# A change to a kernel

A Trainium2 kernel in raw Bass. Each change is traced through the code before it is run; then its result is given, and at the end why.

## The inputs

From the reference program:

~~~python
kernel_name = 'mk_cond_resid_d4_seqx_r4_4c448d'
~~~

The reference program's inputs, by name, type and shape:

~~~text
x: float32 [4, 512, 256]
itok_B_0_8: int32 [4]
itok_B_0_7: int32 [4]
itok_B_0_2: int32 [4]
L0_cond_W1: float32 [10, 256, 64]
L0_cond_b1: float32 [10, 64]
L0_cond_W2: float32 [10, 64, 256]
L0_cond_b2: float32 [10, 256]
L0_cond_gamma: float32 [10, 256]
L0_cond_beta: float32 [10, 256]
L1_cond_weight: float32 [8, 256, 256]
L1_cond_bias: float32 [8, 256]
L2_cond_expert_wi: float32 [4, 256, 1024]
L2_cond_expert_wo: float32 [4, 1024, 256]
L2_cond_share_wi: float32 [3, 256, 1024]
L2_cond_share_wo: float32 [3, 1024, 256]
L2_cond_gate_vecs: float32 [3, 4]
L2_cond_gate_w1: float32 [1024, 256]
L2_cond_gate_w2: float32 [256, 4]
L3_cond_W1: float32 [256, 64]
L3_cond_b1: float32 [64]
L3_cond_v: float32 [64]
~~~

## The kernel

This version passes the check below. Parts that the changes do not touch are left out, as marked.

~~~python
from contextlib import ExitStack
import concourse.bass as bass
from concourse import mybir
ALU = mybir.AluOpType
ACT = mybir.ActivationFunctionType
AX = mybir.AxisListType
F32 = mybir.dt.float32
F32R = mybir.dt.float32r
BF16 = mybir.dt.bfloat16
I32 = mybir.dt.int32
P = 128
NEG = -1e30
# ... lines 13 to 15 left out
    def __init__(self, sem, names, first=0):
        self.sem, self.names, self.first = sem, names.split(), first
    def at(self, i, name):
        return i * len(self.names) + (self.names.index(name) + 1 - self.first * len(self.names))
# ... lines 20 to 25 left out
):
    B, S, D = x.shape
    KD = D // P
    R = S // P
    A = L0_W1.shape[2]
    F = L2_share_wi.shape[2]
    CH = F // P
    NETS = 2 + L2_share_wi.shape[0]
    NG = NETS - 1
    SLOTS = NETS * CH
    PAIRS = SLOTS // 2
# ... lines 37 to 50 left out
    NET_AT = (2, 0, 1, 3, 4)
# ... lines 52 to 54 left out
    GATE_OF = (1, 0, 2, 3)
    GROUP_BANKS = ((1, 0), (2, 0), (1, 0), (2, 0))
    LATE_TSUM = SLOTS - CH
    HS = S // 2
    HALF0_END = SLOTS - CH // 2 - 1
    END_BASE, END_GATE = SLOTS // 2 + 2, HALF0_END + 2
    WARM_XT, WARM_SUBJ = 6, 3
    with ExitStack() as ctx:
        def sb(name, shape, dt=F32):
            return ctx.enter_context(nc.sbuf_tensor(name, shape, dt))
        def psum(name, shape):
            return ctx.enter_context(nc.psum_tensor(name, shape, F32))
        def sem(name):
            return ctx.enter_context(nc.semaphore(name))
# ... lines 69 to 71 left out
        ones = sb("ones", [P, P])
# ... lines 73 to 82 left out
        type_bc_i = sb("type_bc_i", [P, B], I32)
        type_bc = sb("type_bc", [P, B])
# ... lines 85 to 88 left out
        onehot = sb("onehot", [P, B, NT])
        pick = sb("pick", [P, B, NT])
        mix_done = sb("mix_done", [P, 1])
        NPAR = 6 + R
        par = sb("par", [P, B * NPAR])
        gate_w1 = sb("gate_w1", [P, NG * KD, D])
        gate_w2 = sb("gate_w2", [P, KD, NG])
# ... lines 96 to 142 left out
        hid_hi = sb("hid_hi", [P, HB, S], F32R)
        hid_lo = sb("hid_lo", [P, HB, S], F32R)
        netT = sb("netT", [P, NG, KD, S])
        x3T = sb("x3T", [P, KD, S])
        gate_acc = sb("gate_acc", [P, D])
        gate_acc_hi = sb("gate_acc_hi", [P, D], F32R)
# ... lines 149 to 154 stand in the diff
        gate_rec = sb("gate_rec", [P, 1])
        gates = sb("gates", [P, NG])
        attT = sb("attT", [A, S])
        att_split = sb("att_split", [2 * A, S], F32R)
        score_col = sb("score_col", [P, R])
        prefix_max = sb("prefix_max", [P, S + 1])
# ... lines 161 to 186 left out
        gate_w2_rows = values_end[:, 0:NG, 0:D]
        GATE_COPIES = P.bit_length() - 1
        assert NG <= R
# ... lines 190 to 201 left out
        BK = 32
        x_blocks, xT = next_x2T, x1T
        subj_blocks, subj_wT = subj_w, norm[:, 0:KD]
        row_blocks = netT[:, NG - 1].rearrange("p k s -> p (k s)")
        ps_hid = psum("ps_hid", [P, HB, S])
        ps_net = psum("ps_net", [P, 3, S])
        ps_side = psum("ps_side", [P, 2, S])
        types_in, small_in, gate_in = sem("types_in"), sem("small_in"), sem("gate_in")
# ... lines 210 to 214 left out
        zeros_ready, const_ready, const_step, rel_ready, att_w_ready = (
            sem("zeros_ready"), sem("const_ready"), sem("const_step"), sem("rel_ready"), sem("att_w_ready"))
        par_step, par_exp_done, mix_ready = sem("par_step"), sem("par_exp_done"), sem("mix_ready")
        x2_hi_ready, x2_lo_ready = sem("x2_hi_ready"), sem("x2_lo_ready")
        w_hi_ready, w_lo_ready, end_wo_lo_ready = sem("w_hi_ready"), sem("w_lo_ready"), sem("end_wo_lo_ready")
        first_wi_hi, first_wi_lo = sem("first_wi_hi"), sem("first_wi_lo")
# ... lines 221 to 226 stand in the diff
        a_act = Steps(sem("a_act"), "xhi0 xhi1 hid_below hid_up subj_w_hi x1hi0 x1hi1", 1)
        a_dve = Steps(sem("a_dve"), "w1_hi xT0 xT1 xlo0 xlo1 w2_hi w2_up b2_hi b2_lo subj_wT hid_sum hid_hi hid_lo subj_w_lo sum0 sum1 stats sums mean var_eps "
                                    "norm xb0 xb1 x1T0 x1T1 x1lo0 x1lo1 x2T0 x2T1", 1)
        a_pool = Steps(sem("a_pool"), "w1_lo w2_lo rstd", 1)
        p_pe = Steps(sem("p_pe"), "xT0 xT1 hid0 adapt0 adapt1 hid1 adapt2 adapt3 subj_wT normT0 normT1 y0 y1")
        p_act = Steps(sem("p_act"), "xT0 xT1 hid0 xb0 hid1 xb1 norm0 subj_wT norm1")
        p_dve = Steps(sem("p_dve"), "stats0 sum1 stats1 aggr0 var_eps0 stats2 norm0 sum3 stats3 aggr1 var_eps1 x1T00 x1T01 norm1 x1T10 x1T11")
        p_pool = Steps(sem("p_pool"), "rstd0 shift0 rstd1 shift1")
        gate_sum = Steps(sem("gate_added"), "g0k0 g0k1 g1k0 g1k1 g2k0 g2k1 g3k0 g3k1")
# ... lines 236 to 241 left out
        e_act = Steps(sem("e_act"), "last0 gate_h gate_exp gated0 gated1 att0 att1 rows0 rows1 score_col edge wgt0 wgt_hi0 exp0 tsum wgt1 wgt_hi1 exp1 late2 late3")
        e_dve = Steps(sem("e_dve"), "mask gate_max gate_rec gates comb0 comb1 comb2 comb3 mid last10 last11 ones prefix0 prefix1 suffix "
# ... lines 244 to 247 left out
        def c_steps(i, final):
            return (e_pe, e_act, e_dve, 0) if final else (c_pe, c_act, c_dve, i)
        def score_banks(final):
            return (ps_side[:, 0, HS:S], ps_side[:, 1, 0:HS]) if final else (ps_side[:, 1],)
        def tsum_bank(final):
            return ps_net[0:3 * G, 0, 0:VW] if final else ps_side[:, 0, 0:D]
        def tile_cols(t):
            return slice(t * P, (t + 1) * P)
        def pair_to_split(q, last):
            if last and q >= SLOTS - CH - 1:
                return PAIRS - 2 + q - (SLOTS - CH - 1) if q <= SLOTS - CH else None
            return q // 2 + AHEAD - 1 if q % 2 == 0 else None
        def split_by_vector(b, p):
            return b == B - 1 and p >= PAIRS - 2
        def second_slots(q, last):
            if last and q >= SLOTS - CH // 2:
                return (q - 2, q - 1) if q == SLOTS - CH // 2 else (q - 1,)
            own = (q - LAG,) if q >= LAG else ()
            return own + (tuple(range(SLOTS - LAG, SLOTS)) if q == SLOTS - 1 else ())
        def ring(b, q):
            return (b * SLOTS + q) % HB
        def rows_half(h):
            return slice(h * HS, (h + 1) * HS)
        def chunks(q, last):
            if not (last and q >= SLOTS - CH):
                return [(q // 2, q % 2, slice(0, S), slice(0, S))]
            pair, rows = PAIRS - CH // 2 + q % (CH // 2), rows_half(int(q > HALF0_END))
            return [(pair, 0, rows, rows_half(0)), (pair, 1, rows, rows_half(1))]
        LATE = B - 2
# ... lines 277 to 281 left out
        def out_bank(t, mode):
            if mode == "late":
                return (ps_net[:, 2], ps_net[:, 1], ps_hid[:, 0], ps_hid[:, 1])[t][:, 0:VW]
            if mode == "final":
                return (ps_hid[:, 2], ps_side[:, 0], ps_side[:, 1], ps_net[:, 0])[t][:, 0:VW]
            return ps_side[:, t % 2, 0:VW]
        def adapted_bank(r):
            return (ps_net[:, 0], ps_net[:, 1], ps_hid[:, 0], ps_hid[:, 1])[r][:, 0:D]
        def side_by_side(weights):
            return weights[:, :, 0:A], weights[:, :, A:2 * A]
        def set_bias_row(v, dve, here, done):
            one = slice(ONE_HI, ONE_HI + 1)
# ... lines 294 to 300 left out
        def _(sp):
            lang_row, subj_row, type_row = (a.rearrange("(o b) -> o b", o=1) for a in (lang_id, subj_id, type_id))
            def load_blocks(dst, src, sem):
                for k in range(KD):
                    for a in range(P // BK):
                        cols, part = slice(k * P + a * BK, k * P + (a + 1) * BK), slice(a * BK, (a + 1) * BK)
                        sp.dma_start(dst[part, k].rearrange("p (c e) -> p c e", e=BK),
                                     src[:, :, cols].rearrange("o (c j) e -> j (o c) e", j=BK)).then_inc(sem, 16)
            def place_rows(i):
                sp.wait_ge(c_dve.sem, c_dve.at(i, "row_blocks"))
                for a in range(P // BK):
                    for c in range(P // BK):
                        src = row_blocks[a * BK:(a + 1) * BK].rearrange("p (n s) -> p n s", s=P)[:, :, c * BK:(c + 1) * BK]
                        dst = x3_rows[c * BK:(c + 1) * BK].rearrange("p r (k d) -> p (r k) d", d=P)[:, :, a * BK:(a + 1) * BK]
                        sp.dma_start(dst, src).then_inc(rows_in, 16)
# ... lines 316 to 335 left out
            def load_resident():
                sp.dma_start(type_bc_i[:], type_id.rearrange("(o b) -> o b", o=1).to_broadcast([P, B])).then_inc(types_in, 16)
                sp.dma_start(gate_vecs[:], L2_gate_vecs.rearrange("(o t) e -> o (t e)", o=1).to_broadcast([P, NT * NE])).then_inc(small_in, 16)
                with nc.allow_non_contiguous_dma(reason="two vectors, one element to a partition"):
                    sp.dma_start(att_b[:], L3_b1.rearrange("(a o) -> a o", o=1)).then_inc(small_in, 16)
                    for part in (slice(0, A), slice(A, P)):
                        sp.dma_start(att_v[part], L3_v.rearrange("(a o) -> a o", o=1)).then_inc(small_in, 16)
                sp.dma_start(att_w[:], L3_W1.rearrange("(k p) a -> p k a", p=P)).then_inc(small_in, 16)
                sp.dma_start(gate_w2[:], L2_gate_w2.rearrange("(k p) g -> p k g", p=P)).then_inc(gate_in, 16)
            def load_gate():
                with nc.allow_non_contiguous_dma(reason="a small matrix, element by element into one row"):
                    for g in range(NG):
                        sp.dma_start(gate_w2_rows[0:1, g], L2_gate_w2[:, g:g + 1].rearrange("(o d) g -> o (d g)", o=1)).then_inc(gate_row_in, 16)
                sp.dma_start(gate_w1[:], L2_gate_w1.rearrange("(c p) d -> p c d", p=P)).then_inc(gate_in, 16)
            def load_half(b, h, kind):
# ... lines 351 to 353 left out
                cols = slice(part * (F // 2), (part + 1) * (F // 2))
                if net < 2:
                    e = bass.ds(kind + net, 1)
                    wi, wo = L2_expert_wi[e, :, cols], L2_expert_wo[e, cols]
                else:
                    wi, wo = L2_share_wi[net - 2:net - 1, :, cols], L2_share_wo[net - 2:net - 1, cols]
                sp.dma_start(raw_wi[:, slot], wi.rearrange("o (k p) f -> p (o k) f", p=P)).then_inc(raw_in[slot], 16)
                sp.dma_start(raw_wo[:, slot], wo.rearrange("o (c p) d -> p (o c) d", p=P)).then_inc(raw_in[slot], 16)
            def store(i, half):
                sp.wait_ge(c_dve.sem, c_dve.at(i, f"out{2 * half + 1}"))
                store_rows(sp, i, slice(2 * half, 2 * half + 2), out_rows)
            def batch(b, first, last):
                kind = None
                for h in range(HALVES):
# ... lines 368 to 379 left out
                    if first and 2 <= h < 2 + GATE_COPIES:
# ... lines 381 to 383 left out
                        else:
                            sp.wait_ge(gate_row_in, 16 * NG)
# ... lines 386 to 405 left out
            for t in (2, 3):
                sp.wait_ge(e_dve.sem, e_dve.at(0, f"out{t}"))
                store_rows(sp, B - 1, slice(t, t + 1), out_rows)
            sp.wait_ge(out_stored, 32 * B + 16)
        @block.tensor
        def _(pe):
            mm = nc.tensor.matmul
            def product(dst, pairs, before_lo=None, before_last_hi=None):
                for t, (lh, ll, rh, _) in enumerate(pairs):
                    if before_last_hi and t == len(pairs) - 1:
                        pe.wait_ge(*before_last_hi)
                    mm(dst, ll, rh, start=(t == 0), stop=False)
                    mm(dst, lh, rh, start=False, stop=False)
                if before_lo:
                    pe.wait_ge(*before_lo)
                for t, (lh, _, _, rl) in enumerate(pairs):
                    last = mm(dst, lh, rl, start=False, stop=(t == len(pairs) - 1))
                return last
            def product_both(dst, weights, before_lo):
                for k in range(KD):
                    mm(dst, weights[:, k], opT_hi[:, k], start=(k == 0), stop=False)
                pe.wait_ge(*before_lo)
                for k in range(KD):
                    last = mm(dst, weights[:, k], opT_lo[:, k], start=False, stop=(k == KD - 1))
# ... lines 430 to 436 left out
            def transpose_subj(bank):
                for k in range(KD):
                    for o in range(KD):
                        c = k * D + o * P
                        last = nc.tensor.transpose(bank[:, c:c + P], subj_w[:, o, k * P:(k + 1) * P], ident[:])
                        if k == o:
                            last = mm(bank[:, c:c + P], ident[:], ident[:], start=False, stop=True, skip_group_check=True)
                return last
            def adapt_half(bank, h):
                for r in (2 * h, 2 * h + 1):
                    c = slice((r % 2) * D, (r % 2 + 1) * D)
                    rows = slice(r * P, (r + 1) * P)
# ... lines 449 to 451 left out
            def stage_a(slot, i, after_c):
                if slot == A_SLOT["hid"]:
# ... lines 454 to 458 left out
                    product_both(ps_side[:, 0], w1_st, (a_dve.sem, a_dve.at(i, "xlo1"))).then_inc(a_pe.sem, 1)
                if slot == A_SLOT["adapt"]:
                    for t in range(2):
# ... lines 462 to 467 left out
                        adapt_half(ps_side[:, t], t).then_inc(a_pe.sem, 1)
                if 0 <= slot - A_SLOT["y"] < KD:
                    o = slot - A_SLOT["y"]
                    pe.wait_ge(a_act.sem, a_act.at(i, "x1hi0"))
                    product(ps_side[:, o], [(subj_wT_hi[:, k, o * P:(o + 1) * P], subj_wT_lo[:, k, o * P:(o + 1) * P],
                                             opT_hi[:, k], opT_lo[:, k]) for k in range(KD)],
                            (a_dve.sem, a_dve.at(i, "x1lo1")), (a_act.sem, a_act.at(i, "x1hi1"))).then_inc(a_pe.sem, 1)
            def prologue():
# ... lines 476 to 479 left out
                for h in range(2):
                    pe.wait_ge(x0_in[h], 16)
                    transpose_half(ps_side[:, h], x_rows, h).then_inc(p_pe.sem, 1)
# ... lines 483 to 487 left out
                transpose_subj(ps_net[:, 2]).then_inc(p_pe.sem, 1)
# ... lines 489 to 516 left out
            def normalised_rows(h):
# ... lines 518 to 520 left out
                transpose_half(ps_side[:, h], norm, h).then_inc(p_pe.sem, 1)
            def x2_part(h, o):
                for k in range(KD):
                    if o == 0:
                        pe.wait_ge(p_dve.sem, p_dve.at(0, f"x1T{h}{k}"))
                    last = mm(ps_net[:, h, o * HS:(o + 1) * HS], first_subj_wT[:, k, o * P:(o + 1) * P], x1T[:, k, rows_half(h)],
                              start=(o == 0 and k == 0), stop=(k == KD - 1), skip_group_check=True)
                return last
            def row_product(q, h):
                c, dst, rows = slice(q * P, (q + 1) * P), ps_hid[:, ring(0, q), rows_half(h)], rows_half(h)
                pe.wait_ge(first_wi_lo, 1)
                pe.wait_ge(x2_hi_ready, h + 1)
                for k in range(KD):
                    mm(dst, wi_lo[:, 0, k, c], x2T_hi[:, k, rows], start=(k == 0), stop=False)
                    mm(dst, wi_hi[:, 0, k, c], x2T_hi[:, k, rows], start=False, stop=False)
                pe.wait_ge(x2_lo_ready, h + 1)
                for k in range(KD):
                    last = mm(dst, wi_hi[:, 0, k, c], x2T_lo[:, k, rows], start=False, stop=(k == KD - 1))
                return last
            def keep_warm(n, bank):
                for _ in range(n):
                    mm(bank, zeros[:, 0:P], zeros[:], start=True, stop=True)
            def gate_row():
                mm(ps_side[:, 0, 0:D], ones_r[:], gate_acc_hi[:], start=True, stop=False)
# ... lines 545 to 555 stand in the diff
                    last = mm(ps_side[:, 1, 0:NG], gate_h[:, o], gate_w2[:, o], start=(o == 0), stop=(o == KD - 1))
                return last
            def transpose_rows(t, bank):
                for r in (2 * t, 2 * t + 1):
                    for k in range(KD):
                        c = (r % 2) * D + k * P
                        last = nc.tensor.transpose(bank[:, c:c + P], x3T[:, k, r * P:(r + 1) * P], ident[:])
                return last
            def stage_c(slot, i):
# ... lines 565 to 569 left out
                if slot == C_SLOT["att"]:
                    pe.wait_ge(att_w_ready, 2)
                    pe.wait_ge(c_act.sem, c_act.at(i, "x3hi1"))
                    product_both(ps_side[:, 0], att_w_st, (c_dve.sem, c_dve.at(i, "x3lo1"))).then_inc(c_pe.sem, 1)
                attention(slot, i, False)
            def normalised(slot, i):
                if 0 <= slot - A_SLOT["normT"] < KD:
                    k = slot - A_SLOT["normT"]
                    pe.wait_ge(a_dve.sem, a_dve.at(i, "norm"))
                    for r in range(R):
                        last = nc.tensor.transpose(ps_side[:, k, r * P:(r + 1) * P], norm[:, r, k * P:(k + 1) * P], ident[:])
# ... lines 581 to 598 left out
            def pooled(tiles, i, mode):
# ... lines 600 to 603 left out
                    mm(out_bank(t, mode), prob_hi[:, tile_cols(t)], val_hi[:, t], start=True, stop=False)
                    mm(out_bank(t, mode), prob_hi[:, tile_cols(t)], val_lo[:, t], start=False, stop=False)
                for t in tiles:
                    mm(out_bank(t, mode), prob_lo[:, tile_cols(t)], val_hi[:, t], start=False, stop=False)
                pe.wait_ge(c_dve.sem, c_dve.at(i, "wgt_lo"))
                for t in tiles:
# ... lines 610 to 619 stand in the diff
                    gate_scores().then_inc(e_pe.sem, 1)
            def last_attention():
                rows = score_banks(True)
                for h in range(2):
                    for k in range(KD):
                        pe.wait_ge(e_dve.sem, e_dve.at(0, f"last1{k}" if h else "comb3"))
                        last = mm(ps_hid[0:A, h, 0:HS], att_w[:, k], x3T[:, k, rows_half(h)], start=(k == 0), stop=(k == KD - 1))
                    last.then_inc(e_pe.sem, 1)
                for h in range(2):
                    pe.wait_ge(e_act.sem, e_act.at(0, f"att{h}"))
# ... lines 630 to 636 left out
                pe.wait_ge(e_act.sem, e_act.at(0, "rows1"))
                pooled((2, 3), LATE, "late")
                pe.wait_ge(e_dve.sem, e_dve.at(0, "ones"))
                pe.wait_ge(e_act.sem, e_act.at(0, "edge"))
# ... lines 641 to 645 left out
            def last_pooled(half):
                tiles = (2 * half, 2 * half + 1)
                pe.wait_ge(e_act.sem, e_act.at(0, f"exp{half}"))
# ... lines 649 to 656 left out
            def first_product(b, q, first, halved):
# ... lines 658 to 663 left out
                if not (first and q < HB):
                    pe.wait_ge(hid_lo_ready, b * SLOTS + q - HB + 1)
                for t, (pair, n, rows, cols) in enumerate(tiles):
                    w, c = pair % RING, slice(n * P, (n + 1) * P)
                    dst = ps_hid[:, ring(b, q), cols]
                    for k in range(KD):
                        if q == 0:
                            pe.wait_ge(x2_hi_ready, KD * b + k + 1)
                        mm(dst, wi_lo[:, w, k, c], x2T_hi[:, k, rows], start=(k == 0), stop=False)
                        mm(dst, wi_hi[:, w, k, c], x2T_hi[:, k, rows], start=False, stop=False)
                    for k in range(KD):
                        if q == 0:
                            pe.wait_ge(x2_lo_ready, KD * b + k + 1)
                        last = mm(dst, wi_hi[:, w, k, c], x2T_lo[:, k, rows], start=False, stop=(k == KD - 1))
                last.then_inc(hid_done, 1)
            def bank_free(b, net, k):
                if k == 1 and (net > 0 or b > 0):
                    by, i, name = evac_act, (b if net > 0 else b - 1), f"g{(net - 1) % NG}"
                elif k == 0 and (net >= 2 or b > 0):
                    by, i, name = evac_dve, (b if net >= 2 else b - 1), f"g{(net - 2) % NG}"
# ... lines 684 to 686 left out
            def second_product_halved(b, q):
                net, tiles, c = NG - 1, chunks(q, True), q % (CH // 2)
                w, half = tiles[0][0] % RING, int(q > HALF0_END)
                if c == 0:
                    bank_free(b, net, half)
                def term(wo, hid, n, k, start=False, stop=False):
                    return mm(ps_net[:, GROUP_BANKS[net][half], k * HS:(k + 1) * HS], wo[:, w, n, k * P:(k + 1) * P], hid[:, ring(b, q), tiles[n][3]],
                              start=start, stop=stop, skip_group_check=True)
                pe.wait_ge(hid_hi_ready, b * SLOTS + q + 1)
# ... lines 696 to 701 left out
                pe.wait_ge(hid_lo_ready, b * SLOTS + q + 1)
# ... lines 703 to 705 left out
                last.then_inc(net_chunk_done, 1)
            def second_product(b, q, first, halved):
                if halved and q >= SLOTS - CH:
# ... lines 709 to 711 left out
                pe.wait_ge(hid_hi_ready, b * SLOTS + q + 1)
                w = (q // 2) % RING
                for k in range(KD):
                    if opens:
                        bank_free(b, net, k)
                    cols, dst = slice(k * P, (k + 1) * P), ps_net[:, GROUP_BANKS[net][k]]
                    mm(dst, wo_hi[:, w, q % 2, cols], hid_hi[:, slot], start=opens, stop=False)
                    mm(dst, wo_lo[:, w, q % 2, cols], hid_hi[:, slot], start=False, stop=False)
                pe.wait_ge(hid_lo_ready, b * SLOTS + q + 1)
                for k in range(KD):
                    cols, dst = slice(k * P, (k + 1) * P), ps_net[:, GROUP_BANKS[net][k]]
                    last = mm(dst, wo_hi[:, w, q % 2, cols], hid_lo[:, slot], start=False, stop=closes)
                last.then_inc(net_chunk_done, 1)
            def batch(b, first, last):
                for q in range(SLOTS):
# ... lines 727 to 731 left out
                    if last and q == END_GATE:
# ... lines 733 to 739 left out
                    if last and q == END_GATE:
                        last_gates(q + 1)
                if last:
                    second_product(b, SLOTS - 1, first, last)
            prologue()
            batch(0, True, False)
            for b in range(1, B - 1):
                batch(b, False, False)
            batch(B - 1, False, True)
            last_attention()
        @block.scalar
        def _(act):
            fn = nc.scalar.activation
            def stage_a(slot, i, after_c):
# ... lines 754 to 759 left out
                if slot == A_SLOT["hid"]:
                    act.wait_ge(a_pe.sem, a_pe.at(i, "hid"))
                    fn(hT[0:A], ps_side[A:P, 0], ACT.Copy).then_inc(a_act.sem, 1)
# ... lines 763 to 772 left out
            def stage_c(slot, i):
# ... lines 774 to 780 left out
                if slot == C_SLOT["att"]:
                    act.wait_ge(c_pe.sem, c_pe.at(i, "att"))
                    fn(attT[:], ps_side[A:P, 0], ACT.Copy).then_inc(c_act.sem, 1)
# ... lines 784 to 805 left out
            def edge_exp(dve_s, act_s, n, dst, src):
                act.wait_ge(dve_s.sem, dve_s.at(n, "below"))
                fn(dst, src, ACT.Exp).then_inc(act_s.sem, 1)
# ... lines 809 to 812 left out
            def tile_sums_copy(pe_s, act_s, n, dst, final):
                act.wait_ge(pe_s.sem, pe_s.at(n, "tsum"))
                fn(dst, tsum_bank(final), ACT.Copy).then_inc(act_s.sem, 1)
            def gate_hidden():
                act.wait_ge(e_pe.sem, e_pe.at(0, "gate_h"))
                for o in range(KD):
                    last = fn(gate_h[:, o], ps_side[:, 0, o:o + 1].to_broadcast([P, P]), ACT.Relu)
                last.then_inc(e_act.sem, 1)
            def gated(n):
                half = netT[:, n, :, rows_half(1)]
                act.wait_ge(e_dve.sem, e_dve.at(0, "gates"))
                fn(half, half, ACT.Copy, scale=gates[:, GATE_OF[n]:GATE_OF[n] + 1]).then_inc(e_act.sem, 1)
            def last_gates(slot):
                if slot == END_GATE - 1:
                    act.wait_ge(net_chunk_done, (B - 1) * SLOTS + HALF0_END + 1)
                    fn(netT[:, NG - 1, :, 0:HS], ps_net[:, GROUP_BANKS[NG - 1][0]].rearrange("p (k s) -> p k s", k=KD), ACT.Copy).then_inc(e_act.sem, 1)
                    gate_hidden()
                if slot == END_GATE:
                    act.wait_ge(e_dve.sem, e_dve.at(0, "gate_max"))
                    fn(gate_e[:], ps_side[:, 1, 0:NG], ACT.Exp, bias=neg_gmax[:], accum_out=gate_den[:]).then_inc(e_act.sem, 1)
                if slot == END_GATE + 1:
                    gated(1)
            def last_rows():
                for h in range(2):
                    act.wait_ge(e_pe.sem, e_pe.at(0, f"att{h}"))
                    fn(attT[:, rows_half(h)], ps_hid[0:A, h, 0:HS], ACT.Tanh, bias=att_b[:]).then_inc(e_act.sem, 1)
                for h in range(2):
                    act.wait_ge(e_pe.sem, e_pe.at(0, f"rows{h}"))
                    fn(last_values[:, 2 * h:2 * h + 2, 0:D], ps_hid[:, h].rearrange("p (r d) -> p r d", d=D), ACT.Copy).then_inc(e_act.sem, 1)
                act.wait_ge(e_pe.sem, e_pe.at(0, "score_col"))
                fn(score_col[:], ps_hid[:, 2, 0:R], ACT.Copy).then_inc(e_act.sem, 1)
            def late_out():
                act.wait_ge(e_dve.sem, e_dve.at(0, "late_rden1"))
                for t in (2, 3):
                    fn(norm[:, t], out_bank(t, "late")[:, 0:D], ACT.Copy, scale=rden_late[:, t:t + 1]).then_inc(e_act.sem, 1)
            def last_probabilities():
                def weights(h):
# ... lines 850 to 852 left out
                    last.then_inc(e_act.sem, 1)
                    act.wait_ge(e_act.sem, e_act.at(0, f"wgt{h}"))
                    act.wait_ge(c_pe.sem, c_pe.at(LATE, "out3"))
                    fn(wgt_st[0:3 * G, rows_half(h)], wgt[0:3 * G, 1, rows_half(h)], ACT.Copy).then_inc(e_act.sem, 1)
                def probabilities(h):
# ... lines 858 to 860 left out
                    last.then_inc(e_act.sem, 1)
                edge_exp(e_dve, e_act, 0, edge_diag[:].rearrange("p (t w) -> p t w", w=3 * G + 1)[:, :, 0:3 * G:G],
# ... lines 863 to 865 left out
                tile_sums_copy(e_pe, e_act, 0, tsum[0:3 * G], True)
                weights(1)
                probabilities(1)
            def split_weights(b, p, free):
                w, half = p % RING, p // HP
                act.wait_ge(raw_in[half % 2], 32 * ((HALVES // 2) * b + half // 2 + 1))
                if free:
                    act.wait_ge(net_chunk_done, b * SLOTS + 2 * (p - RING) + 2)
                c = slice((p % HP) * 2 * P, (p % HP + 1) * 2 * P)
# ... lines 875 to 886 left out
            def evacuate(b, net):
                act.wait_ge(net_chunk_done, b * SLOTS + GROUP_END[net])
                if net == 0 and b > 0:
                    act.wait_ge(c_dve.sem, c_dve.at(b - 1, "comb13"))
                fn(netT[:, net, 1], ps_net[:, GROUP_BANKS[net][1]], ACT.Copy).then_inc(evac_act.sem, 1)
            def batch(b, first, last):
                for q in range(SLOTS):
                    if not (first and q < HB):
                        act.wait_ge(net_chunk_done, b * SLOTS + q - HB + 1)
                    if last and q == END_GATE + 1:
                        gated(0)
                    act.wait_ge(hid_done, b * SLOTS + q + 1)
# ... lines 899 to 918 left out
                if not last:
                    act.wait_ge(base_ready, b + 1)
                    split_x2(b + 1)
                    evacuate(b, NG - 1)
            def halves(bank):
                return bank.rearrange("p (k s) -> p k s", k=KD)
            for h in range(2):
                rows = slice(h * R // 2, (h + 1) * R // 2)
                act.dma_start(x_rows[:, rows], x[0:1, rows_half(h)].rearrange("o (r p) d -> p (o r) d", p=P)).then_inc(x0_in[h], 16)
            act.wait_ge(zeros_ready, 2)
            fn(score_col[:, 0:1], ones[:, 0:1], ACT.Copy)
            subj = act.value_load(subj_id.rearrange("(o b) -> o b", o=1)[0:1, 0:1], min_val=0, max_val=L1_weight.shape[0] - 1)
            for h in range(2):
                act.wait_ge(p_pe.sem, p_pe.at(0, f"xT{h}"))
                fn(x1T[:, :, rows_half(h)], halves(ps_side[:, h]), ACT.Copy).then_inc(p_act.sem, 1)
# ... lines 934 to 936 left out
            def x_beta(h):
                for k in range(KD):
                    last = fn(xbT[:, k, rows_half(h)], halves(ps_side[:, h])[:, k], ACT.Identity, bias=beta[:, k:k + 1])
# ... lines 940 to 953 left out
            net, cols = NET_AT[0] - 2, slice(0, F // 2)
            act.dma_start(raw_wi[:, 0], L2_share_wi[net:net + 1, :, cols].rearrange("o (k p) f -> p (o k) f", p=P)).then_inc(raw_in[0], 16)
            act.dma_start(raw_wo[:, 0], L2_share_wo[net:net + 1, cols].rearrange("o (c p) d -> p (o c) d", p=P)).then_inc(raw_in[0], 16)
# ... lines 957 to 962 left out
            fn(first_subj_wT.rearrange("p k d -> p (k d)"), ps_net[:, 2], ACT.Copy).then_inc(p_act.sem, 1)
# ... lines 964 to 970 left out
            for h in range(2):
                act.wait_ge(p_pe.sem, p_pe.at(0, f"y{h}"))
                for o in range(KD):
                    last = fn(x2T_hi[:, o, rows_half(h)], halves(ps_net[:, h])[:, o], ACT.Identity, bias=subj_b[:, o:o + 1])
                last.then_inc(x2_hi_ready, 1)
            batch(0, True, False)
            for b in range(1, B - 1):
                batch(b, False, False)
            batch(B - 1, False, True)
# ... lines 980 to 983 left out
            store_rows(act, LATE, slice(2, 4), norm)
        @block.vector
        def _(dve):
            v = nc.vector
            def stage_a(slot, i):
# ... lines 989 to 1012 left out
                if slot == A_SLOT["hid"]:
                    dve.wait_ge(a_act.sem, a_act.at(i, "hid_below"))
                    dve.wait_ge(b1_in, 16 * (i + 1))
                    v.scalar_tensor_tensor(out=hT[0:A], in0=ps_side[0:A, 0], scalar=b1[:], in1=hT[0:A],
# ... lines 1017 to 1025 left out
                if slot == A_SLOT["adapt"]:
                    dve.wait_ge(x_in, 16 * i)
                    for t in range(2):
                        dve.wait_ge(a_pe.sem, a_pe.at(i, f"adapt{t}"))
                        rows = slice(2 * t, 2 * t + 2)
                        v.tensor_tensor(norm[:, rows].rearrange("p r d -> p (r d)"), ps_side[:, t],
                                        x_rows[:, rows].rearrange("p r d -> p (r d)"), ALU.add).then_inc(a_dve.sem, 1)
                if slot == A_SLOT["stats"]:
                    here("sum1")
                    norm_steps(slice(0, R), here, lambda ins: ins.then_inc(a_dve.sem, 1))
# ... lines 1036 to 1040 left out
                if slot == A_SLOT["norm"]:
                    dve.wait_ge(a_pool.sem, a_pool.at(i, "rstd"))
                    for r in range(R):
                        last = v.tensor_scalar(norm[:, r], norm[:, r], mean[:, r:r + 1], rstd[:, r:r + 1], ALU.subtract, ALU.mult)
                    last.then_inc(a_dve.sem, 1)
                if 0 <= slot - A_SLOT["normT"] < KD:
# ... lines 1047 to 1049 left out
                    v.scalar_tensor_tensor(out=x1T[:, k], in0=ps_side[:, k], scalar=gamma[:, k:k + 1], in1=xbT[:, k],
                                           op0=ALU.mult, op1=ALU.add).then_inc(a_dve.sem, 1)
# ... lines 1052 to 1056 left out
                if 0 <= slot - A_SLOT["y"] < KD:
# ... lines 1058 to 1061 left out
                    v.scalar_tensor_tensor(out=next_x2T[:, k], in0=ps_side[:, k], scalar=subj_b[:, k:k + 1], in1=x1T[:, k],
                                           op0=ALU.add, op1=ALU.add).then_inc(a_dve.sem, 1)
            def make_mask(i, final):
                _, _, dve_s, n = c_steps(i, final)
                v.scalar_tensor_tensor(out=shut[:], in0=tile_sign[:], scalar=par_of(i)[:, 2:3], in1=own_tile[:], op0=ALU.is_equal, op1=ALU.max)
                v.tensor_scalar(mask[:], rel_sign[:], par_of(i)[:, 2:3], NEG, ALU.is_equal, ALU.mult).then_inc(dve_s.sem, 1)
            def gate_chain(part, i, final):
                pe_s, act_s, dve_s, n = c_steps(i, final)
                if part == 1:
# ... lines 1071 to 1074 left out
                    v.tensor_reduce(neg_gmax[:], ps_side[:, 1, 0:NG] if final else gate_logits[:], AX.X, ALU.max, negate=True).then_inc(dve_s.sem, 1)
                if part == 2:
                    dve.wait_ge(act_s.sem, act_s.at(n, "gate_exp"))
                    v.reciprocal(gate_rec[:], gate_den[:]).then_inc(dve_s.sem, 1)
                    dve.wait_ge(dve_s.sem, dve_s.at(n, "gate_rec"))
                    v.tensor_scalar(gates[:], gate_e[:], gate_rec[:, 0:1], None, ALU.mult).then_inc(dve_s.sem, 1)
                    dve.wait_ge(dve_s.sem, dve_s.at(n, "gates"))
                    dve.wait_ge(base_ready, i + 1)
# ... lines 1083 to 1088 stand in the diff
                for n in {END_GATE: (0,), END_GATE + 1: (1, 2), END_GATE + 2: (3,)}.get(slot, ()):
                    if n > 0:
                        dve.wait_ge(e_dve.sem, e_dve.at(0, f"comb{n - 1}"))
# ... lines 1092 to 1097 stand in the diff
                v.scalar_tensor_tensor(out=half, in0=netT[:, NG - 2, :, rows_half(1)],
                                       scalar=gates[:, GATE_OF[NG - 2]:GATE_OF[NG - 2] + 1], in1=half, op0=ALU.mult, op1=ALU.add).then_inc(e_dve.sem, 1)
                dve.wait_ge(e_dve.sem, e_dve.at(0, "mid"))
                dve.wait_ge(net_chunk_done, B * SLOTS)
                for k in range(KD):
                    v.scalar_tensor_tensor(out=half[:, k], in0=ps_net[:, GROUP_BANKS[NG - 1][1], k * HS:(k + 1) * HS],
                                           scalar=gates[:, GATE_OF[NG - 1]:GATE_OF[NG - 1] + 1], in1=half[:, k],
                                           op0=ALU.mult, op1=ALU.add).then_inc(e_dve.sem, 1)
                v.memset(last_values[:, :, D:VW], 1.0).then_inc(e_dve.sem, 1)
            def stage_c(slot, i):
# ... lines 1108 to 1111 left out
                if slot == C_SLOT["gate_split"]:
                    dve.wait_ge(gate_sum.sem, gate_sum.at(i, "g3k1"))
                    v.tensor_copy(gate_acc_hi[:], gate_acc[:]).then_inc(c_dve.sem, 1)
                    here("gate_hi")
                    v.tensor_tensor(gate_acc_lo[:], gate_acc[:], f32(gate_acc_hi[:]), ALU.subtract).then_inc(c_dve.sem, 1)
                if slot == C_SLOT["gate_scores"]:
# ... lines 1118 to 1120 left out
                    for g in range(NG):
                        last = v.scalar_tensor_tensor(out=prob[:].rearrange("p f (g d) -> p (f g) d", d=D)[:, g], in0=ps_side[:, 0, 0:D], scalar=0.0, in1=gate_w2_rows[:, g],
                                                      op0=ALU.max, op1=ALU.mult, accum_out=gate_logits[:, g:g + 1])
# ... lines 1124 to 1127 left out
                if 0 <= slot - C_SLOT["comb"] < NG:
                    n = slot - C_SLOT["comb"]
                    for k in range(KD):
                        if n > 0:
                            here(f"comb{k}{n - 1}")
                        v.scalar_tensor_tensor(out=x3T[:, k], in0=netT[:, n, k], scalar=gates[:, GATE_OF[n]:GATE_OF[n] + 1], in1=x3T[:, k],
                                               op0=ALU.mult, op1=ALU.add).then_inc(c_dve.sem, 1)
# ... lines 1135 to 1144 left out
                if slot == C_SLOT["att"]:
                    dve.wait_ge(c_act.sem, c_act.at(i, "att_below"))
                    v.scalar_tensor_tensor(out=attT[:], in0=ps_side[0:A, 0], scalar=att_b[:], in1=attT[:],
# ... lines 1148 to 1154 left out
            def prefix_scan(row, part, gate, initial):
                c = slice(part.start + 1, part.stop + 1)
                return v.tensor_tensor_scan(prefix_max[:, c], row, gate.to_broadcast([P, part.stop - part.start]), initial, ALU.max, ALU.min)
            def suffix_scan(row, part, gate, initial):
                c = slice(part.stop - 1, part.start - 1 if part.start else None, -1)
# ... lines 1160 to 1163 left out
            def max_with_suffix(part):
                c = slice(part.start + 1, part.stop + 1)
# ... lines 1166 to 1171 left out
            def tile_tops(i, par_c):
# ... lines 1173 to 1180 left out
                done(v.tensor_scalar(neg_top[:], tile_top[:], -1.0, None, ALU.mult))
# ... lines 1182 to 1198 left out
            def weight_bias():
                return v.tensor_scalar(w_bias[:], shut[:], NEG, own_top[:, 0:1], ALU.mult, ALU.add)
            def vector_tile_sums(i):
# ... lines 1202 to 1204 left out
                v.scalar_tensor_tensor(out=tile_pick[:], in0=tile_row[:], scalar=1.0, in1=tile_exp_sum[:], op0=ALU.mult, op1=ALU.mult,
                                       accum_out=tile_den[:, 0:1])
                for k in range(KD):
                    for t in range(R):
                        last = v.scalar_tensor_tensor(out=products[k][:, tile_cols(t)], in0=x3T[:, k, tile_cols(t)], scalar=1.0, in1=tile_exp[:, tile_cols(t)],
                                                      op0=ALU.mult, op1=ALU.mult, accum_out=tile_sums_T[:, k, t:t + 1])
# ... lines 1211 to 1222 left out
            def attention(slot, i, final):
                (row,), par_c, whole = score_banks(False), par_of(i), slice(0, S)
# ... lines 1225 to 1231 left out
                if slot == C_SLOT["scores"]:
                    dve.wait_ge(c_pe.sem, c_pe.at(i, "score_row"))
                    diag = prob[:, 0].rearrange("p (t j) -> p t j", j=P)
                    v.tensor_tensor(diag, row.rearrange("p (t j) -> p t j", j=P),
                                    ident[:].rearrange("p (o j) -> p o j", o=1).to_broadcast([P, R, P]), ALU.mult).then_inc(c_dve.sem, 1)
# ... lines 1237 to 1267 left out
            def last_attention():
# ... lines 1269 to 1283 left out
                dve.wait_ge(e_act.sem, e_act.at(0, "score_col"))
# ... lines 1285 to 1306 left out
                dve.wait_ge(e_act.sem, e_act.at(0, "tsum"))
# ... lines 1308 to 1334 left out
            def output(n, i):
# ... lines 1336 to 1343 left out
                for t in tiles:
                    v.scalar_tensor_tensor(out=out_rows[:, t], in0=out_bank(t, "loop")[:, 0:D], scalar=rden[:, t:t + 1], in1=x3_rows[:, t],
                                           op0=ALU.mult, op1=ALU.add).then_inc(c_dve.sem, 1)
# ... lines 1347 to 1474 left out
            def evacuate(b, net):
                dve.wait_ge(net_chunk_done, b * SLOTS + GROUP_END[net])
                v.tensor_copy(netT[:, net, 0], ps_net[:, GROUP_BANKS[net][0]]).then_inc(evac_dve.sem, 1)
            def add_gate_terms(i, net):
                if net == 0:
                    dve.wait_ge(gate_in, 32)
                for k in (0, 1):
# ... lines 1482 to 1484 left out
                    if net == 0 and k == 0:
                        v.tensor_scalar(gate_acc[:], weight, row, None, ALU.mult).then_inc(gate_sum.sem, 1)
                    else:
                        dve.wait_ge(gate_sum.sem, gate_sum.at(i, f"g{net}k{k}") - 1)
                        v.scalar_tensor_tensor(out=gate_acc[:], in0=weight, scalar=row, in1=gate_acc[:],
                                               op0=ALU.mult, op1=ALU.add).then_inc(gate_sum.sem, 1)
            def split_end_wo(p):
                w, half, t = p % RING, p // HP, slice(2 * (p % HP), 2 * (p % HP) + 2)
                dve.wait_ge(w_hi_ready, (B - 1) * PAIRS + p + 1)
                v.tensor_tensor(wo_lo[:, w], raw_wo[:, half % 2, t], f32(wo_hi[:, w]), ALU.subtract).then_inc(end_wo_lo_ready, 1)
            def batch(b, first, last):
                for q in range(SLOTS):
                    dve.wait_ge(hid_hi_ready, b * SLOTS + q + 1)
# ... lines 1498 to 1521 left out
            v.memset(ones[:], 1.0).then_inc(zeros_ready, 1)
# ... lines 1523 to 1544 left out
        def _(pool):
# ... lines 1546 to 1556 left out
            def last_rows():
                pool.wait_ge(base_ready, B)
                half = x3T[:, :, rows_half(1)]
                for n in range(NG - 2):
                    if n > 0:
                        pool.wait_ge(e_pool.sem, e_pool.at(0, f"comb{n - 1}"))
                    pool.wait_ge(e_act.sem, e_act.at(0, f"gated{n}"))
                    g.tensor_tensor(half, netT[:, n, :, rows_half(1)], half, ALU.add).then_inc(e_pool.sem, 1)
                part = slice(2 * G, 3 * G)
                for h in range(2):
                    rows = rows_half(h)
                    pool.wait_ge(e_act.sem, e_act.at(0, f"wgt_hi{h}"))
                    g.tensor_tensor(wgt_st[part, rows], wgt[part, 1, rows], f32(wgt_st[part, rows]), ALU.subtract).then_inc(e_pool.sem, 1)
                pool.wait_ge(e_pool.sem, e_pool.at(0, "wgt_lo1"))
                for t in (2, 3):
                    pool.wait_ge(e_act.sem, e_act.at(0, f"late{t}"))
# ... lines 1573 to 1604 left out
            for h in range(2):
# ... lines 1606 to 1609 left out
                g.tensor_tensor(neg_shift[:, r], neg_mean[:, r], rstd[:, r], ALU.mult).then_inc(p_pool.sem, 1)
# ... lines 1611 to 1631 left out
            g.tensor_scalar(jcol[:, 1], jcol_i[:], -1.0, float(S), ALU.mult, ALU.add).then_inc(rel_ready, 1)
# ... lines 1633 to 1659 left out
~~~

## The check

Each version is built for the chip and then run in the instruction-level simulator with its race detector on. The run must end, and the outputs must be finite and agree with the reference within bounds. A version can fail by a data race, a semaphore race, a deadlock, NaN or inf, wrong values, a read of memory that it has not written, or a refusal by the build. The simulator fills memory that was never written with NaN and refuses most reads of bytes that still belong to an earlier tile.

## Change 1, to the kernel above

~~~diff
--- before.py
+++ after.py
@@ -149,6 +149,7 @@
         gate_acc_lo = sb("gate_acc_lo", [P, D], F32R)
         gate_logits = sb("gate_logits", [P, NG])
         gate_h = subj_w[:, :, 0:P]
+        end_row = sb("end_row", [P, KD])
         neg_gmax = sb("neg_gmax", [P, 1])
         gate_e = sb("gate_e", [P, NG])
         gate_den = sb("gate_den", [P, 1])
@@ -221,6 +222,7 @@
         hid_done, hid_hi_ready, hid_lo_ready = sem("hid_done"), sem("hid_hi_ready"), sem("hid_lo_ready")
         net_chunk_done = sem("net_chunk_done")
         base_ready = sem("base_ready")
+        end_row_ready = sem("end_row_ready")
         evac_act = Steps(sem("evac_act"), "g0 g1 g2 g3")
         evac_dve = Steps(sem("evac_dve"), "g0 g1 g2 g3")
         a_pe = Steps(sem("a_pe"), "hid adapt0 adapt1 normT0 normT1 y0 y1", 1)
@@ -545,11 +547,7 @@
                 return mm(ps_side[:, 0, 0:D], ones_r[:], gate_acc_lo[:], start=False, stop=True)
             def gate_columns():
                 for o in range(KD):
-                    cols, dst = slice(o * P, (o + 1) * P), ps_side[:, 0, o:o + 1]
-                    mm(dst, gate_acc[:, cols], ones[:, 0:1], start=(o == 0), stop=False, skip_group_check=True)
-                    for k in range(KD):
-                        last = mm(dst, gate_w1[:, GATE_OF[NG - 1] * KD + k, cols], netT[:, NG - 1, k, 0:1],
-                                  start=False, stop=(k == KD - 1), skip_group_check=True)
+                    last = mm(ps_side[:, 0, o:o + 1], gate_acc[:, o * P:(o + 1) * P], ones[:, 0:1], start=(o == 0), stop=True, skip_group_check=True)
                 return last
             def gate_scores():
                 for o in range(KD):
@@ -610,10 +608,8 @@
                     mm(out_bank(t, mode), wgt_st[:, tile_cols(t)], tsum[:], start=False, stop=True).then_inc(c_pe.sem, 1)
             def last_gates(slot):
                 if slot == END_GATE:
-                    pe.wait_ge(gate_in, 32)
-                    pe.wait_ge(gate_sum.sem, gate_sum.at(B - 1, "g2k1"))
                     pe.wait_ge(c_dve.sem, c_dve.at(LATE, "tsum_lo"))
-                    pe.wait_ge(e_act.sem, e_act.at(0, "last0"))
+                    pe.wait_ge(gate_sum.sem, gate_sum.at(B - 1, "g3k1"))
                     gate_columns().then_inc(e_pe.sem, 1)
                 if slot == END_GATE + 1:
                     pe.wait_ge(e_act.sem, e_act.at(0, "gate_h"))
@@ -1083,6 +1079,8 @@
             def last_gates(slot):
                 if slot == SLOTS - CH + 1:
                     make_mask(B - 1, True)
+                if slot == END_GATE - 1:
+                    last_gate_terms()
                 if slot == END_GATE:
                     for part in (1, 2):
                         gate_chain(part, B - 1, True)
@@ -1092,6 +1090,14 @@
                     half = x3T[:, :, rows_half(0)]
                     v.scalar_tensor_tensor(out=half, in0=netT[:, n, :, rows_half(0)], scalar=gates[:, GATE_OF[n]:GATE_OF[n] + 1], in1=half,
                                            op0=ALU.mult, op1=ALU.add).then_inc(e_dve.sem, 1)
+            def last_gate_terms():
+                dve.wait_ge(net_chunk_done, (B - 1) * SLOTS + HALF0_END + 1)
+                v.tensor_copy(end_row[:], ps_net[:, GROUP_BANKS[NG - 1][0]].rearrange("p (k s) -> p k s", k=KD)[:, :, 0]).then_inc(end_row_ready, 1)
+                dve.wait_ge(end_row_ready, 1)
+                for k in range(KD):
+                    dve.wait_ge(gate_sum.sem, gate_sum.at(B - 1, f"g{NG - 1}k{k}") - 1)
+                    v.scalar_tensor_tensor(out=gate_acc[:], in0=gate_w1[:, GATE_OF[NG - 1] * KD + k], scalar=end_row[:, k:k + 1], in1=gate_acc[:],
+                                           op0=ALU.mult, op1=ALU.add).then_inc(gate_sum.sem, 1)
             def last_rows():
                 half = x3T[:, :, rows_half(1)]
                 dve.wait_ge(e_pool.sem, e_pool.at(0, "comb1"))
~~~

### Trace

1. Hunks, in order.
 - 149: adds SBUF `end_row` `[P, KD]`, fp32.
 - 221: adds semaphore `end_row_ready`.
 - 545: `gate_columns` loses its `gate_w1`/`netT` matmuls. One matmul per `o` remains, into `ps_side[:, 0, o:o + 1]`.
 - 610: PE `last_gates` drops the waits on `gate_in` 32 and on `last0`, and moves from `g2k1` to `g3k1`.
 - 1083: VectorE calls `last_gate_terms()` at `END_GATE - 1`.
 - 1092: `last_gate_terms` copies row 0 of `ps_net[:, GROUP_BANKS[NG - 1][0]]` to `end_row`, then adds two terms to `gate_acc`.

2. Storage and operands. `D // P` is `KD`, and `netT[:, net, 0]`/`[:, net, 1]` together with the `g*k0`/`g*k1` names give KD = 2, so `end_row` is 8 bytes per partition. The copy reads PSUM viewed as `p k s`, element s = 0: shape `[128, 2]`, fp32, with a step of HS = 256. VectorE may read PSUM and write SBUF, and the destination has the same shape. The `scalar_tensor_tensor` takes `gate_w1[...]` `[P, D]`, a `[P, 1]` fp32 pointer scalar and `gate_acc` `[P, D]`, the same form as `add_gate_terms`. These operands are legal.

3. Does the shorter `gate_columns` keep its PSUM flags right? For o = 0, `start=True` clears the bank's bits and overwrites column 0. For o = 1, `start=False` meets a clear bit at column 1 and overwrites. Column 0 is already complete, so its bit no longer matters. The sum over partitions of `gate_acc` now has to contain the fourth network's terms. The old matmul added sum over p of `gate_w1[p, c] * netT[p, 3, k, 0]`. The new code adds the same product per partition into `gate_acc` before the sum with `ones`. The arithmetic agrees.

4. Counts of `gate_sum`. The sequence has 8 names and `first` = 0, so `at(B-1, "g3k0") - 1` = 8(B-1) + 6, which is `g2k1`, the former last step. For k = 1 the wait is 8(B-1) + 7, reached by the k = 0 increment. The final value 8B is the `g3k1` that PE waits for. The read-after-write on `gate_acc` is ordered by those waits. `end_row` is ordered by `end_row_ready` ≥ 1, which only one increment can meet. No semaphore race appears in these lines.

5. Removed waits. `gate_in` 32: VectorE waits for it in `add_gate_terms` at net 0, and PE no longer reads `gate_w1` here. `last0`: PE no longer reads `netT` in `gate_columns`. VectorE's comb3 reads `netT[:, 3]` later, after `gate_chain`, whose `gate_exp` wait follows `last0` on the in-order ScalarE queue and the same `e_act` sequence. PE's next step waits for `gate_h`, which follows `last0`, so a later PE write of `ps_net[:, 2]` for "late" output comes after ScalarE's read. PE's `g3k1` wait also covers VectorE's read of that bank. These uses close.

6. Deadlock? `HALF0_END` = SLOTS - CH/2 - 1 and `END_GATE` = `HALF0_END` + 2, so the new call is at slot SLOTS - CH/2. At that slot PE's `second_slots` gives `(q - 2, q - 1)`, the latter being `HALF0_END`, so `net_chunk_done` can reach (B-1)·SLOTS + HALF0_END + 1 in that slot. That product needs `hid_lo` only of an earlier slot. PE waits for `g3k1` at `END_GATE`. VectorE starts slot `END_GATE - 1` with `hid_hi_ready` for that slot, from ScalarE. ScalarE then blocks in `gate_hidden` on PE. A cycle would need ScalarE's `last_gates(END_GATE - 1)` to come before its hidden product of that slot; that placement is in the left-out lines 899 to 918, after the printed `hid_done` wait. No cycle is shown. The VectorE dispatch in lines 1498 to 1521 is also unprinted.

7. Who else touches the PSUM bank that `end_row` reads? `GROUP_BANKS[3]` is `(2, 0)`, so index 0 selects `ps_net[:, 2]`. The new VectorE lines are `dve.wait_ge(net_chunk_done, (B - 1) * SLOTS + HALF0_END + 1)` followed by the copy out of bank 2. ScalarE's `last_gates` at the same slot has `act.wait_ge(net_chunk_done, (B - 1) * SLOTS + HALF0_END + 1)` followed by `fn(netT[:, NG - 1, :, 0:HS], ps_net[:, GROUP_BANKS[NG - 1][0]]...)`, a read of the whole of bank 2 on all 128 partitions.

8. Does anything order the two reads? ScalarE increments `e_act` to `last0` after its copy, but `last_gate_terms` waits for no `e_act` value. VectorE increments `end_row_ready`, which ScalarE never waits for. ScalarE's next wait, `gate_h`, comes after its copy, and VectorE's first later wait on the gate steps comes after its own. Earlier hidden-layer handshakes order nothing after the common release. One semaphore value therefore releases both engines at nearly the same time.

9. Is a pair of reads harmless? In data terms nothing changes. The Trainium skill's PSUM page says, however, that ScalarE and VectorE accesses to one bank × quadrant at the same time raise `PSUM_COLLISION`, reads against reads included, even on disjoint columns, with wrong data for the readers. The full-bank ScalarE copy spans 512 columns, so an early two-element VectorE read falls inside it. In the printed code `evacuate` gives the two engines different banks, and `gate_exp` reads `ps_side[:, 1]` only after `gate_max`; such pairs are apart or ordered.

10. PE's next writes to `ps_net` are those of half 1, into bank 0, so PE does not collide with bank 2.

11. Weighing. Arithmetic, counts and removed waits hold. The unordered pair in step 8 stands on every schedule: ScalarE's `last0` copy and VectorE's `end_row` copy share bank 2 with no semaphore between them. The likely first failure is a PSUM bank conflict reported as a race. The residual doubt is whether the detector counts two reads.

Verdict before the run: it fails with a data race (chance of passing: 33 in 100).

### Result

The version failed with a data race.

~~~text
PsumBankConflict: PSUM bank conflict (core 0): Activation READ(ps_net) and the earlier DVE READ(ps_net) both use PSUM bank 5, partitions 0-31, and nothing orders them: the earlier instruction is DVE instruction #613 and engine Activation is only synchronized with DVE instructions through #611.
Prior Instruction I-6068 : DVE TensorCopy wait:S[net_chunk_done]>=156 out=[dt.float32@end_row_set:[[2, 128], [1, 2]]] in=[dt.float32@ps_net_set+1024:[[1536, 128], [256, 2]]]  update:S[end_row_ready]++1
Current Instruction I-4872 : ACT Activation wait:S[net_chunk_done]>=156 out=[dt.float32@netT_set+3072:[[4096, 128], [512, 2], [1, 256]]] in=[dt.float32@ps_net_set+1024:[[1536, 128], [1, 512]], 0, 1, 0] func=ActivationFunctionType.Copy  update:S[e_act]++1
~~~

## Trying a fix

Step 8 found it: the DVE TensorCopy (#613) into `end_row` and the Activation copy into `netT` both leave on `net_chunk_done` >= 156 and read bank 5, `ps_net[:, 2]`. One cure is for VectorE to wait for `last0`.

~~~diff
--- before.py
+++ after.py
@@ -1092,4 +1092,5 @@
                                            op0=ALU.mult, op1=ALU.add).then_inc(e_dve.sem, 1)
             def last_gate_terms():
+                dve.wait_ge(e_act.sem, e_act.at(0, "last0"))
                 dve.wait_ge(net_chunk_done, (B - 1) * SLOTS + HALF0_END + 1)
                 v.tensor_copy(end_row[:], ps_net[:, GROUP_BANKS[NG - 1][0]].rearrange("p (k s) -> p k s", k=KD)[:, :, 0]).then_inc(end_row_ready, 1)
~~~

ScalarE increments `last0` on completing its copy, so the VectorE read follows it; PE's `g3k1` wait covers later writes. ScalarE copies before it blocks in `gate_hidden`, so the new wait closes no printed cycle. Later `e_act` increments come from the same engine in order. The risk is a hidden second fault: the left-out VectorE dispatch must place the `g2k1` addition ahead of this call. That placement is likely, so a pass is favoured. Chance of passing: 84 in 100.

The patched version passed the check.

The run confirms that waiting for `last0` puts VectorE's copy after ScalarE's, and that the left-out dispatch causes no deadlock in the simulator; the patched version was not run on a chip. The patch cures the fault. The fourth network's gate terms now start after ScalarE's copy. The `net_chunk_done` wait kept beside it is now implied by `last0`.

## Why change 1 failed

The deciding rule is in the message and in the Trainium skill's PSUM page: two engines on one bank × quadrant must be ordered, reads included. In the passing kernel VectorE did not read the bank here; its gate term came from PE reading `netT` after `last0`.

The fault can show on a chip: that page reports `PSUM_COLLISION`, status 1004 and wrong data for colliding readers when accesses overlap. This kernel on a chip: not run.

The trace in hindsight. The forecast was right. Steps 7 and 8 decided it. The result settles the doubt in step 11, "whether the detector counts two reads": it does. The wait value in step 4, 8(B-1) + 6 for `g2k1`, recounts correctly, as does `END_GATE - 1` = SLOTS - CH/2 in step 6. Step 6 left ScalarE's and VectorE's dispatch open because lines 899 to 918 and 1498 to 1521 are left out; the patched version ran to its end with them as they are. Step 8 rests on them too, which it does not say: VectorE enters that slot only after `hid_hi_ready` for it, so a ScalarE copy placed before that increment would already have been ordered before VectorE's read. The message, which finds nothing between the two reads, settles that point.

To carry over. When a change gives a second engine an access to a PSUM bank, check that semaphore waits order it against every access of another engine to the same bank and quadrant, reads against reads included; a shared wait on the producer does not order two readers.
